# A change to a kernel

A Trainium2 kernel in raw Bass. Each change is traced through the code before it is run; then its result is given, and at the end why.

## The inputs

From the reference program:

~~~python
kernel_name = 'mk_adj_preln_d2_adj_r2_5b7474'
_drawn_inputs = setup_inputs
def setup_inputs(seed: int=0):
    np.random.seed(seed)
    _w = jnp.asarray
    def _rec_inputs():
        import jax
        import jax.numpy as jnp
        _gk = jax.random.key(seed)
        x = -0.000929 + 1 * jax.random.normal(jax.random.fold_in(_gk, 1), (4096, 128), jnp.float32)
        _w = (1.0 + jnp.arange(4096, dtype=jnp.float32)) ** (-0.5)
        _w = _w / _w.mean()
        _pij = jnp.clip(0.000976562 * _w[:, None] * _w[None, :], 0.0, 1.0)
        _a = jax.random.uniform(jax.random.fold_in(_gk, 2), (4096, 4096)) < _pij
        adj = _a.astype(jnp.int32)
        return (x, adj)
    x, adj = _rec_inputs()
    def _L0_gnn_setup():
        import jax, jax.numpy as jnp
        import numpy as np
        NEG_INF = -9000000000000000.0
        ALPHA = 0.2
        key = jax.random.key(seed)
        k1, k2, k3, k4 = jax.random.split(key, 4)
        N, F_IN, H, D = (4096, 128, 4, 32)
        h = jax.random.normal(k1, (N, F_IN), dtype=jnp.float32)
        adj = jax.random.randint(k2, (N, N), 0, 2, dtype=jnp.int32)
        W = jax.random.normal(k3, (F_IN, H * D), dtype=jnp.float32) * (1.0 / np.sqrt(F_IN))
        a = jax.random.normal(k4, (1, H, 2 * D), dtype=jnp.float32)
        return {'h': h, 'adj': adj, 'W': W, 'a': a}
    _L0_gnn_all = _L0_gnn_setup()
    _L0_gnn_in = {k: v for k, v in _L0_gnn_all.items() if k in ('W', 'a')}
    del _L0_gnn_all
    def _L1_gnn_setup():
        import jax, jax.numpy as jnp
        import numpy as np
        from jax import lax
        N = 4096
        D = 128
        CHUNK = 128
        key = jax.random.key(seed)
        k1, k2 = jax.random.split(key)
        x = jax.random.normal(k1, (N, D), dtype=jnp.float32)
        adj = jax.random.randint(k2, (N, N), 0, 2, dtype=jnp.int32)
        return {'x': x, 'adj': adj}
    _L1_gnn_all = _L1_gnn_setup()
    _L1_gnn_in = {k: v for k, v in _L1_gnn_all.items() if k in ()}
    del _L1_gnn_all
    return {'x': x, 'adj': adj, 'L0_gnn_W': _L0_gnn_in['W'], 'L0_gnn_a': _L0_gnn_in['a']}
def setup_inputs(seed=0):
    import zlib
    import numpy as np
    out = dict(_drawn_inputs(seed))
    spreads = {}
    factors = {}
    for name, (base, spread) in spreads.items():
        noise = np.random.default_rng([zlib.crc32(name.encode()), seed]).standard_normal(out[name].shape)
        drawn = base * np.exp(spread * noise) if base else spread * noise
        out[name] = jnp.asarray(drawn.astype(out[name].dtype))
    for name, factor in factors.items():
        out[name] = (out[name] * factor).astype(out[name].dtype)
    return out
~~~

## The kernel

This version passes the check below. Parts that the changes do not touch are left out, as marked.

~~~python
from contextlib import ExitStack
import concourse.bass as bass
from concourse import mybir
F32 = mybir.dt.float32
I32 = mybir.dt.int32
I16 = mybir.dt.int16
BF16 = mybir.dt.bfloat16
F16 = mybir.dt.float16
ALU = mybir.AluOpType
ACT = mybir.ActivationFunctionType
AX = mybir.AxisListType.X
P = 128
# ... lines 13 to 15 left out
class Chain:
    def __init__(self, eng, sem, base=0):
        self.eng, self.sem, self.base, self.n = eng, sem, base, 0
    def step(self, ins):
        self.n += 1
        ins.then_inc(self.sem, 1)
        self.eng.wait_ge(self.sem, self.base + self.n)
def general_path(nc, x, adj, W, a, out):
    N, D = x.shape
    H = a.shape[1]
    HD = a.shape[2] // 2
    T = N // P
# ... lines 28 to 32 left out
    with ExitStack() as top:
        def sb(name, shape, dt=F32):
            return top.enter_context(nc.sbuf_tensor(name, shape, dt))
        ps = top.enter_context(nc.psum_tensor("ps", [P, 8, 512], F32))
        ident = sb("ident", [P, P])
# ... lines 38 to 47 left out
        adjt = sb("adjt", [P, N], I32)
# ... lines 49 to 57 left out
        def layernorm(tag, load_x):
            with ExitStack() as ctx:
                def sem(name):
                    return ctx.enter_context(nc.semaphore(f"{tag}_{name}"))
# ... lines 62 to 74 left out
                def _(pool):
                    if load_x:
                        nc.gpsimd.memset(ident[:, :], 0.0).then_inc(id0, 1)
                        pool.wait_ge(id0, 1)
                        nc.gpsimd.affine_select(out=ident[:, :], in_=ident[:, :], compare_op=ALU.not_equal, fill=1.0,
                                                base=0, pattern=[[-1, P]], channel_multiplier=1).then_inc(id1, 1)
# ... lines 81 to 83 left out
                def _(dve):
                    ch = Chain(dve, chain)
# ... lines 86 to 161 left out
        def dense_attention():
            with ExitStack() as ctx:
                def sem(name):
                    return ctx.enter_context(nc.semaphore(f"g0_{name}"))
                adj_in = sem("adj_in"); x_in = sem("x_in"); chain = sem("chain"); e_ready = sem("e_ready"); p_ready = sem("p_ready")
# ... lines 167 to 169 left out
                C = T // 4
                STEPS = 2 + H * 6 + 4
# ... lines 172 to 177 left out
                def _(dve):
                    nc.vector.memset(hp[:, :], 0.0).then_inc(tile_done, 1)
                    dve.wait_ge(tile_done, 1)
                    with dve.Fori(0, T) as t:
                        ch = Chain(dve, chain, t * STEPS)
# ... lines 183 to 206 left out
                def _(act):
                    with act.Fori(0, T) as t:
                        for h in range(H):
                            act.wait_ge(e_ready, t * H + h + 1)
                            nc.scalar.activation(u[:, :], u[:, :], ACT.Exp, bias=nmax[:, h:h + 1],
                                                 accum_out=rsum[:, h:h + 1]).then_inc(p_ready, 1)
# ... lines 213 to 242 left out
        def dense_max():
            with ExitStack() as ctx:
                def sem(name):
                    return ctx.enter_context(nc.semaphore(f"g1_{name}"))
                NB = 4
                mask_in = [sem(f"mask_in{b}") for b in range(NB)]
# ... lines 249 to 252 left out
                def _(sp):
                    with sp.Fori(0, N // NB) as i:
                        for b in range(NB):
                            sp.wait_ge(copied, i * NB + NB)
                            sp.dma_start(tb[:, b, :].bitcast(I32), adj[bass.ds(i * NB + b, 1), :].broadcast_to([P, N])).then_inc(mask_in[b], 16)
                    sp.wait_ge(summed, T)
                    sp.dma_start(out_v, hn[:, :, :]).then_inc(out_done, 16)
                    sp.wait_ge(out_done, 16)
                @block.vector
                def _(dve):
                    nc.vector.memset(pooled[:, 0:NB], 0.0).then_inc(copied, NB)
                    dve.wait_ge(copied, NB)
                    with dve.Fori(0, N // NB) as i:
                        for b in range(NB):
                            dve.wait_ge(mask_in[b], i * 16 + 16)
                            nc.vector.memset(pooled[:, NB:NB + 1], 0.0)
                            nc.vector.tensor_tensor_reduce(out=u[:, :], in0=hT[:, :], in1=tb[:, b, :].bitcast(I32), scale=1.0, scalar=0.0,
                                                           op0=ALU.mult, op1=ALU.max, accum_out=pooled[:, b:b + 1]).then_inc(row_done, 1)
                            dve.wait_ge(row_done, i * NB + b + 1)
                        nc.vector.tensor_scalar(outT[:, bass.ds(i * NB, NB)], pooled[:, 0:NB], 1.0, None, ALU.mult).then_inc(copied, NB)
                        dve.wait_ge(copied, i * NB + 2 * NB)
                    for t in range(T):
                        dve.wait_ge(tr_done, t + 1)
                        nc.vector.tensor_tensor(hn[:, t, :], ps[:, t % 4, 0:D], xs[:, t, :], ALU.add).then_inc(summed, 1)
                @block.tensor
                def _(pe):
                    pe.wait_ge(copied, N + NB)
                    for t in range(T):
                        if t >= 4:
                            pe.wait_ge(summed, t - 3)
                        nc.tensor.transpose(ps[:, t % 4, 0:P], outT[:, t * P:(t + 1) * P], ident[:, :]).then_inc(tr_done, 1)
# ... lines 284 to 287 left out
def edge_batches(tiles):
# ... lines 289 to 293 left out
    cuts = [1, 2, 4, 7, 11, 16, 22, 28, tiles]
# ... lines 295 to 300 stand in the diff
        self.units = [u for b in self.batches for u in b]
        self.n, self.nb = len(self.units), len(self.batches)
        self.unit0, self.size, self.at, self.block0, self.free_after = [], [], [], [], []
# ... lines 304 to 318 left out
        for i, user in enumerate(users):
            at = sum(room[:i % 3])
# ... lines 321 to 326 left out
        for k, batch in enumerate(self.batches):
            at = 0 if k == self.nb - 1 else self.word_room
# ... lines 329 to 333 left out
        self.last = [max(i for i in range(self.n) if self.units[i][0] == t) for t in range(tiles)]
# ... lines 335 to 339 left out
def edge_path(nc, x, adj, W, a, out, top, missed):
    N, D = x.shape
    H = a.shape[1]
    HD = a.shape[2] // 2
    T = N // P
    WX = D + 2 * H
    C = N // BITS
    plan = Plan(T)
    RING = plan.ring
# ... lines 349 to 355 stand in the diff
    wh_v = wh_table.rearrange("(t p) d -> p t d", p=P)
    h1_v = h1_table.rearrange("(t p) d -> p t d", p=P)
    out_v = out.rearrange("(t p) d -> p t d", p=P)
    def sb(name, shape, dt=F32):
        return top.enter_context(nc.sbuf_tensor(name, shape, dt))
    ps = top.enter_context(nc.psum_tensor("psf", [P, 8, 512], F32))
    ident = sb("identf", [P, P])
    identb = sb("identb", [P, P], BF16)
    iota = sb("iota", [P, MAXB * P], I16)
    xs = sb("xsf", [P, T, D])
    idx = sb("idx", [P, NB], I32)
    meta = sb("meta", [P, NB, 3])
    kq = sb("kq", [P, NB])
    last_q = sb("last_q", [P, NB])
    keep = sb("keep", [P, NB])
    def edge_attention():
      with ExitStack() as ctx:
        def sbl(name, shape, dt=F32):
            return ctx.enter_context(nc.sbuf_tensor(name, shape, dt))
        def sem(name):
            return ctx.enter_context(nc.semaphore(name))
        U = max(len(b) for b in plan.batches)
        XW = max(len(b) * (b[0][3] + MW) for b in plan.batches)
        SK = max(sum(u[5] for u in b) * b[0][3] for b in plan.batches)
# ... lines 380 to 386 stand in the diff
        near = sbl("near", [P, 2, MAXB * P], I16)
        slots = sbl("slots", [P, 32], I16)
        hn = G[:, 0:T, 0:D]
        whsum = G[:, 40:44, 0:D]
# ... lines 391 to 398 stand in the diff
        qpos = sbl("qpos", [P, MAXB])
        rown = sbl("rown", [P, 1])
        X = sbl("X", [P, 2, XW])
# ... lines 402 to 404 left out
        wd = sbl("wd", [P, plan.word_room])
        wi = sbl("wi", [P, UK], I32)
# ... lines 407 to 412 left out
        jq = sbl("jq", [P, 5, SIZE])
# ... lines 414 to 419 left out
        mv = sbl("mv", [P, 8, H])
# ... lines 421 to 427 stand in the diff
        hp = sbl("hp_f", [P, U, D])
# ... lines 429 to 439 left out
        abc = OQ[:, 8:10, :].rearrange("p a b -> p (a b)")
# ... lines 441 to 447 stand in the diff
        tr0_done, hT_ready, mm0_done, whx_ready = sem("tr0_done"), sem("hT_ready"), sem("mm0_done"), sem("whx_ready")
# ... lines 449 to 466 left out
        POINTS = 4
# ... lines 468 to 485 left out
        def words_free(k, j):
            n = taken(k, j)
            return min(max([t for t in range(T) if plan.last[t] < n], default=-1) + 2, T - 1)
        assert all(taken(k, POINTS - 1) >= plan.unit0[k + 1] + len(plan.batches[k + 1]) for k in range(NBT - 1))
        @block.sync
        def _(sp):
            sp.dma_start(wx[:, 0:D], W).then_inc(w_in, 16)
# ... lines 493 to 499 stand in the diff
                g = slice(c * T // 4, (c + 1) * T // 4)
                sp.dma_start(xs[:, g, :], x_v[:, g, :]).then_inc(x_in[c], 16)
# ... lines 502 to 506 left out
        def _(pool):
            ch = Chain(pool, pchain)
            ch.step(nc.gpsimd.memset(ident[:, :], 0.0))
            nc.gpsimd.affine_select(out=ident[:, :], in_=ident[:, :], compare_op=ALU.not_equal, fill=1.0,
                                    base=0, pattern=[[-1, P]], channel_multiplier=1).then_inc(ident_ready, 1)
# ... lines 512 to 520 stand in the diff
                           allow_small_or_imprecise_dtypes=True).then_inc(consts, 1)
            nc.gpsimd.iota(slots[:, :], pattern=[[1, 32]], base=0, channel_multiplier=0,
                           allow_small_or_imprecise_dtypes=True).then_inc(consts, 1)
            nc.gpsimd.iota(rown[:, :], pattern=[[0, 1]], base=1, channel_multiplier=1,
                           allow_small_or_imprecise_dtypes=True).then_inc(consts, 1)
            nc.gpsimd.memset(avg[:, :], 1.0 / N).then_inc(consts, 1)
            ch.step(nc.gpsimd.memset(tri[:, :], 1.0))
            nc.gpsimd.affine_select(out=tri[:, :], in_=tri[:, :], compare_op=ALU.is_gt, fill=0.0,
                                    base=0, pattern=[[1, P]], channel_multiplier=-1).then_inc(consts, 1)
            pool.wait_ge(consts, NCONST)
# ... lines 531 to 543 left out
            for k in range(NBT + 4):
                for u, t in enumerate(pool_tiles(k - 2)):
                    pool.wait_ge(p_ready, k - 1)
                    at = plan.at[k - 2] + plan.off[k - 2][u]
                    n = plan.batches[k - 2][u][5]
                    g = G[:, at:at + n, 0:D].rearrange("p b (h d) -> p b h d", h=H)
                    nc.gpsimd.tensor_tensor(g, g, G[:, at:at + n, D:D + H].rearrange("p b (h o) -> p b h o", o=1).broadcast_to(
                        [P, n, H, HD]), ALU.mult).then_inc(g_pool, 1)
# ... lines 552 to 561 left out
                if tl:
                    pool.wait_ge(var1_ready, 2 * (k - 3))
                    g = slice(tl[0], tl[-1] + 1)
                    ch.step(nc.gpsimd.tensor_tensor(rstd[:, g], veps[:, g], half[:, g], ALU.pow))
# ... lines 566 to 579 stand in the diff
                    act.wait_ge(rstd0_ready, g // 2 + 1)
                for k in range(4):
                    t = 4 * g + k
                    w = ps[:, 2 + 2 * (g % 2) + k // 2, (k % 2) * WX:(k % 2 + 1) * WX]
                    nc.scalar.activation(whx[:, t, :], w, ACT.Copy, scale=rstd[:, t:t + 1]).then_inc(whx_ready, 1)
# ... lines 585 to 587 left out
            for g in range(T // 4 + 1):
                if g < T // 4:
                    act.wait_ge(tr0_done, g + 1)
                    if g >= 2:
# ... lines 592 to 614 stand in the diff
                    act.wait_ge(rstd1_ready, f)
                    if f >= 3:
# ... lines 617 to 622 left out
                if k < NBT:
                    for j in range(0, plan.size[k], 8):
                        nb = min(8, plan.size[k] - j)
                        act.wait_ge(oqt_done, oq_n[k] + j // 8 + 1)
                        nc.scalar.copy(OQ[:, plan.at[k] + j:plan.at[k] + j + nb, :],
                                       ps[:, 5 - 2 * ((oq_n[k] + j // 8) % 2), :].bitcast(BF16)[:, 0:nb * P].rearrange("p (b q) -> p b q", q=P)
                                       ).then_inc(oq_ready, 1)
                for j in plan.whole(k - 2):
# ... lines 631 to 643 stand in the diff
                    nc.scalar.copy(mwh[:, :], ps[:, 7, 0:D]).then_inc(mean_ready, 1)
                for j, t in enumerate(plan.tiles(k - 2)):
                    act.wait_ge(agg_done, t + 1)
# ... lines 647 to 664 stand in the diff
                for k in range(4):
                    last = nc.tensor.matmul(ps[:, 7, 0:D], avg[:, :], whsum[:, k, :], start=(k == 0), stop=(k == 3))
# ... lines 667 to 669 left out
            for g in range(T // 4 + 1):
# ... lines 671 to 688 left out
                if g == 2:
                    pe.wait_ge(consts, NCONST)
                    pe.wait_ge(packw_ready, BITS + 1)
                    pack(0)
            pe.wait_ge(hT_ready, T // 4)
            pe.wait_ge(whx_ready, T)
            packs = 0
            def pack_to(last):
                nonlocal packs
                while packs < last:
                    packs += 1
                    pack(packs)
            for k in range(NBT + 2):
                K = plan.batches[min(k, NBT - 1)][0][3]
                if k < NBT:
                    pe.wait_ge(x_ready, k + 1)
                    nu = len(plan.batches[k])
                    Xk = X[:, k % 2, 0:nu * (K + MW)].rearrange("p (u w) -> p u w", u=nu)
                    nc.tensor.matmul(ps[:, 2, 512 - nu:512], tri[:, :], Xk[:, :, K + 1], start=True, stop=True).then_inc(off_done, 1)
                pack_to(words_free(k, 0))
                if plan.whole(k - 2):
                    pe.wait_ge(max_ready, k - 2)
                    nblk = 0
                    for j in plan.whole(k - 2):
                        for u, unit in enumerate(plan.batches[j]):
                            for b in range(unit[5]):
                                last = nc.tensor.matmul(ps[:, 4, nblk * 12:nblk * 12 + 12], Rm[:, plan.at[j] + plan.off[j][u] + b, :],
# ... lines 716 to 719 left out
                if k < NBT:
# ... lines 721 to 730 left out
                    for j in range(0, plan.size[k], 8):
# ... lines 732 to 734 left out
                        for b in range(j, min(j + 8, plan.size[k])):
                            last = nc.tensor.transpose(ps[:, 5 - 2 * (n % 2), :].bitcast(BF16)[:, (b - j) * P:(b - j + 1) * P],
                                                       Rm[:, plan.at[k] + b, :], identb[:, :])
                        last.then_inc(oqt_done, 1)
                if k == 0:
                    means()
                pack_to(words_free(k, 1))
                pack_to(words_free(k, 2))
                if 0 <= k - 1 < NBT:
                    j = k - 1
                    Kj = plan.batches[j][0][3]
                    pe.wait_ge(e2_ready, j + 1)
                    pe.wait_ge(oq_ready, oq_n[j + 1])
                    for u, unit in enumerate(plan.batches[j]):
                        for b in range(unit[5]):
                            o = plan.off[j][u] + b
                            last = nc.tensor.matmul(ps[:, 4, u * Kj * H:(u + 1) * Kj * H], OQ[:, plan.at[j] + o, :],
                                                    E2[:, o * Kj * H:(o + 1) * Kj * H], start=(b == 0), stop=(b == unit[5] - 1))
                    last.then_inc(rowe_done, 1)
                for t in plan.tiles(k - 2):
# ... lines 755 to 757 left out
                    blocks = [plan.at[j] + plan.off[j][u] + b for j in plan.whole(k - 2)
                              for u, unit in enumerate(plan.batches[j]) if unit[0] == t for b in range(unit[5])]
                    for n, b in enumerate(blocks):
                        last = nc.tensor.matmul(ps[:, 6 + t % 2, 0:D + H], OQ[:, b, :], G[:, b, 0:D + H],
                                                start=(n == 0), stop=(n == len(blocks) - 1))
                    last.then_inc(agg_done, 1)
                pack_to(words_free(k, 3))
        @block.vector
        def _(dve):
            ch = Chain(dve, chain)
            step = ch.step
            V = nc.vector
            def mark(ins):
                ch.n += 1
                ins.then_inc(chain, 1)
                return ch.n
            def need(n):
                dve.wait_ge(chain, n)
            def apart(ins):
                n = mark(ins)
                yield
                need(n)
            def together(*stages):
                stages = list(stages)
                while stages:
                    stages = [st for st in stages if next(st, True) is None]
            def spread(ap, n, k):
# ... lines 785 to 791 stand in the diff
            for k in range(2):
                n = mark(V.tensor_tensor(wa[:, :, k, :], ab[:, :, k, :], wx[:, 0:D].rearrange("p (h d) -> p h d", h=H), ALU.mult))
            need(n)
            V.tensor_reduce(wx[:, D:D + H], wa[:, :, 1, :], AX, ALU.add).then_inc(wx_ready, 1)
            V.tensor_reduce(wx[:, D + H:D + 2 * H], wa[:, :, 0, :], AX, ALU.add).then_inc(wx_ready, 1)
            for c in range(4):
# ... lines 798 to 806 left out
                V.tensor_scalar(veps[:, g], agg[:, g, 1], EPS, None, ALU.add).then_inc(var0_ready, 1)
                for t in ts[POOL_LN:]:
                    last = V.tensor_scalar(hn[:, t, :], xs[:, t, :], agg[:, t, 0:1], 0.0, ALU.subtract, ALU.max)
                last.then_inc(c0_ready, 1)
            dve.wait_ge(consts, NCONST)
            words_at = {}
            def take_words(k, j):
                for v in range(0 if k < 0 else taken(k, j - 1), taken(k, j)):
                    t, r, F, _, GR, _ = plan.units[v]
                    b = plan.batch_of_unit[v]
                    at = plan.word_at[v]
                    dve.wait_ge(packed, t + 1)
                    words = ps[:, t % 2, :].rearrange("p (m g f) -> p f g m", g=GR, f=F)
                    for g in range(GR):
                        last = V.max(wd[:, at + g * 8:at + g * 8 + 8], words[:, r, g, :])
                        if g < GR - 1:
                            words_at[b] = mark(last)
                    last.then_inc(words_used, 1)
            def extract(k):
                batch = plan.batches[k]
                nu, K, GR = len(batch), batch[0][3], batch[0][4]
                wdk = wd[:, plan.word_at[plan.unit0[k]]:][:, 0:nu * 8 * GR].rearrange("p (u w) -> p u w", u=nu)
                dve.wait_ge(words_used, plan.unit0[k] + nu)
                yield
                need(words_at[k])
                if 8 * GR > K:
                    for q in range(K // 8):
                        for u in range(nu):
                            n = mark(V.max(wsel[:, u * K + 8 * q:u * K + 8 * q + 8], wdk[:, u, :]))
                        if q < K // 8 - 1:
                            for u in range(nu):
                                yield
                                need(n - nu + 1 + u)
                                m = mark(V.match_replace(wdk[:, u, :], wsel[:, u * K + 8 * q:u * K + 8 * q + 8],
                                                         wdk[:, u, :], 0.0))
                            yield
                            need(m)
                    yield
                    need(n)
# ... lines 846 to 852 stand in the diff
                if k >= 2:
# ... lines 854 to 871 left out
                V.tensor_reduce(Xk[:, :, K + 1], vk, AX, ALU.add).then_inc(x_ready, 1)
            def rows_of_edges(k):
# ... lines 874 to 901 left out
                V.tensor_tensor(Xb[:, 2, 0:W_], Xr[:, 0:W_], Xb[:, 1, 0:W_], ALU.subtract).then_inc(xb_ready, 1)
                made, used = {}, {}
                for p0 in range(0, nu, 2):
                    pair = range(p0, min(p0 + 2, nu))
                    for u in pair:
                        B = batch[u][5]
# ... lines 908 to 912 left out
                    for u in pair:
                        B = batch[u][5]
                        at = plan.at[k] + plan.off[k][u]
                        yield
                        need(made[u])
                        ins = V.tensor_tensor(Rm[:, at:at + B, :].rearrange("p b q -> p (b q)"), near[:, u % 2, 0:B * P],
# ... lines 919 to 922 left out
            def edges(k):
                batch = plan.batches[k]
                nu, K, S = len(batch), batch[0][3], plan.size[k]
                bl = slice(plan.block0[k], plan.block0[k] + S)
                at = slice(plan.at[k], plan.at[k] + S)
# ... lines 928 to 937 left out
                need(n)
                eqk = eq[:, k % 2, 0:S * K].rearrange("p (b k) -> p b k", b=S)
                pr = prod[:, 0:S * K].rearrange("p (b k) -> p b k", b=S)
                yield from apart(V.tensor_tensor(eqk, slots[:, 0:K].rearrange("p (o k) -> p o k", o=1).broadcast_to([P, S, K]),
# ... lines 942 to 947 stand in the diff
                need(n)
                yield from apart(V.tensor_scalar(jq[:, 3, 0:S].bitcast(I32), jq[:, 1, 0:S].bitcast(I32), C - 1, None, ALU.bitwise_and))
                yield from apart(V.scalar_tensor_tensor(out=jq[:, 4, 0:S], in0=jq[:, 2, 0:S].bitcast(I32), scalar=float(C),
                                            in1=jq[:, 3, 0:S].bitcast(I32), op0=ALU.mult, op1=ALU.add))
                V.tensor_scalar(idx[:, bl], jq[:, 4, 0:S], -float((127 + 9) * C), 0.0, ALU.add, ALU.max).then_inc(idx_ready, 1)
            def scores(k):
                K, S = plan.batches[k][0][3], plan.size[k]
                at = slice(plan.at[k], plan.at[k] + S)
# ... lines 956 to 962 left out
            def maxima(k):
# ... lines 964 to 981 left out
                V.tensor_tensor(m_[:, :, 2, :], mm, m_[:, :, 1, :], ALU.subtract).then_inc(max_ready, 1)
            def less_max(k):
                dve.wait_ge(mback_done, k)
                n0 = 0
                for j in plan.whole(k):
                    S = plan.size[j]
                    at = slice(plan.at[j], plan.at[j] + S)
# ... lines 989 to 991 left out
                    V.tensor_scalar(dq[:, at, :], dq[:, at, :], 0.0, None, ALU.min).then_inc(d_ready, 1)
                    n0 += S
            def weigh(k):
                for j in plan.whole(k):
                    dve.wait_ge(p_ready, j + 1)
                    for u, unit in enumerate(plan.batches[j]):
                        if unit[0] in pool_tiles(j):
                            continue
                        at = plan.at[j] + plan.off[j][u]
                        bl = slice(at, at + unit[5])
# ... lines 1002 to 1007 left out
            def finish(k):
                tl = plan.tiles(k)
                nt = len(tl)
# ... lines 1011 to 1019 stand in the diff
                                ag[:, 0:nt, 0:D].rearrange("p t (h d) -> p t h d", h=H),
                                den[:, 0:nt, :].rearrange("p t (h o) -> p t h o", o=1).broadcast_to([P, nt, H, HD]),
                                ALU.mult).then_inc(ag_used, 1)
# ... lines 1023 to 1028 left out
                V.tensor_scalar(mn[:, 0:nt, :], hp[:, 0:nt, :], 0.0, None, ALU.min).then_inc(elu_in, 1)
            def finish_rest(k):
                tl = plan.tiles(k)
                nt = len(tl)
# ... lines 1033 to 1047 left out
                V.tensor_scalar(veps[:, g], agg[:, g, 1], EPS, None, ALU.add).then_inc(var1_ready, 1)
                V.tensor_scalar(bias[:, g], agg[:, g, 0], -1.0, None, ALU.mult).then_inc(var1_ready, 1)
# ... lines 1050 to 1052 left out
            for k in range(NBT + 4):
# ... lines 1054 to 1057 left out
                take_words(k, 1)
                together(*when(plan.whole(k - 2), less_max, k - 2), *when(new, edges, k), *when(plan.tiles(k - 3), finish, k - 3))
# ... lines 1060 to 1069 stand in the diff
    def edge_max():
      with ExitStack() as ctx:
        def sbl(name, shape, dt=F32):
            return ctx.enter_context(nc.sbuf_tensor(name, shape, dt))
        def sem(name):
            return ctx.enter_context(nc.semaphore(name))
# ... lines 1076 to 1080 left out
        onesf = sbl("onesf", [P, P])
        Fl = sbl("Fl", [P, 3, P])
        S = sbl("S", [P, 5, P])
# ... lines 1084 to 1089 left out
        scan_done, back_done, sb_ready, ol_ready, pool_done, pool_used, out_ready, stored, miss_done, mchain = (
            sem("scan_done"), sem("back_done"), sem("sb_ready"), sem("ol_ready"), sem("pool_done"), sem("pool_used"),
            sem("out_ready"), sem("stored"), sem("miss_done"), sem("mchain"))
# ... lines 1093 to 1103 left out
        def _(act):
            for n in range(NB + 4):
                if n < NB:
                    if n >= 3:
                        act.wait_ge(fps_done, n - 2)
                    nc.scalar.activation(dg[:, n % 3, :], identb[:, :], ACT.Copy, scale=keep[:, n:n + 1]).then_inc(diag_ready, 1)
# ... lines 1110 to 1119 left out
                        act.wait_ge(pool_done, m - 3)
                    nc.scalar.copy(Sb[:, m % 4, :], ps[:, 3 + m % 2, 0:P]).then_inc(sb_ready, 1)
# ... lines 1122 to 1128 stand in the diff
                    if n >= 2:
                        pe.wait_ge(fl_ready, n - 1)
                    nc.tensor.matmul(ps[:, 7 * (n % 2), 0:P], ones[:, :], dg[:, n % 3, :], start=True, stop=True
                                     ).then_inc(fps_done, 1)
                if 0 <= n - 1 < NB:
# ... lines 1134 to 1137 left out
                    nc.tensor.transpose(ps[:, 1 + m % 2, 0:P], G1[:, m % NG, :], ident[:, :]).then_inc(tr_done, 1)
                if 0 <= n - 3 < NB:
# ... lines 1140 to 1143 left out
                    nc.tensor.transpose(ps[:, 3 + m % 2, 0:P], S[:, m % 5, :], ident[:, :]).then_inc(back_done, 1)
# ... lines 1145 to 1154 left out
        def _(dve):
            V = nc.vector
            ch = Chain(dve, mchain)
# ... lines 1158 to 1164 stand in the diff
                    dve.wait_ge(tr_done, n + 1)
                    if n >= 5:
# ... lines 1167 to 1177 left out
                if m in LASTB:
                    i = LASTB[m]
                    t, r, F, K, GR, B = plan.units[i]
                    dve.wait_ge(pool_done, m + 1)
                    o = ps[:, 5 + i % 2, 0:P]
                    if F > 1:
# ... lines 1184 to 1189 left out
                        if r == F - 1:
                            V.tensor_tensor(rows_out[:, t, :], pl[:, 0, :], xs[:, t, :], ALU.add).then_inc(out_ready, 1)
                    else:
                        V.tensor_tensor(rows_out[:, t, :], o, xs[:, t, :], ALU.add).then_inc(pool_used, 1)
        @block.sync
        def _(sp):
            for t in range(T):
                sp.wait_ge(pool_used, plan.last[t] + 1)
                if t == 0:
                    sp.wait_ge(out_ready, 1)
                sp.dma_start(out_v[:, t, :], rows_out[:, t, :]).then_inc(stored, 16)
            sp.wait_ge(stored, 16 * T)
    edge_attention()
    edge_max()
def gnn_kernel(nc, x, adj, W, a, out):
    with ExitStack() as kept:
        missed = kept.enter_context(nc.sbuf_tensor("missed", [P, 4], F32))
# ... lines 1207 to 1231 left out
~~~

## The check

Each version is built for the chip and then run in the instruction-level simulator with its race detector on. The run must end, and the outputs must be finite and agree with the reference within bounds. A version can fail by a data race, a semaphore race, a deadlock, NaN or inf, wrong values, a read of memory that it has not written, or a refusal by the build. The simulator fills memory that was never written with NaN and refuses most reads of bytes that still belong to an earlier tile.

## Change 1, to the kernel above

~~~diff
--- before.py
+++ after.py
@@ -295,6 +295,7 @@
     return [hubs[0:4], hubs[4:8]] + [[unit(t) for t in range(a, b)] for a, b in zip(cuts, cuts[1:])]
 BITS = 8
 BIG = 1e30
+WORD = 2.0 ** -25
 class Plan:
     def __init__(self, tiles):
         self.batches = edge_batches(tiles)
@@ -349,7 +350,7 @@
     NV, NB, NBT = plan.n, plan.blocks, plan.nb
     MAXB = max(g[5] for g in plan.units)
     MW = 7
-    NA = 4
+    NA = 5
     wh_table = nc.dram_tensor("wh_table", [N, WX], F32).ap()
     h1_table = nc.dram_tensor("h1_table", [N, D], F32).ap()
     x_v = x.rearrange("(t p) d -> p t d", p=P)
@@ -380,7 +381,6 @@
         UK = max(len(b) * b[0][3] for b in plan.batches)
         SIZE = max(plan.size)
         adjt = sbl("adjf", [P, NA, N // 2], I32)
-        adjb = sbl("adjb", [P, 2, N], BF16)
         Rm = sbl("Rm", [P, RING, P], BF16)
         OQ = sbl("OQ", [P, RING, P])
         G = sbl("G", [P, RING, WX])
@@ -391,8 +391,8 @@
         hTb = OQ[:, 0:8, :]
         whx = OQ[:, 24:24 + -(-T * WX // P), :].rearrange("p a b -> p (a b)")[:, 0:T * WX].rearrange("p (t w) -> p t w", w=WX)
         tri = sbl("tri", [P, P])
-        packw = sbl("packw", [P, BITS, P], BF16)
-        ones_b = sbl("ones_b", [1, P], BF16)
+        packw = sbl("packw", [P, BITS, P], F16)
+        ones_b = sbl("ones_b", [1, P], F16)
         cnum = sbl("cnum", [1, C], F16)
         avg = sbl("avg", [P, P])
         maskk = sbl("maskk", [P, BITS], I32)
@@ -421,7 +421,10 @@
         mrow = sbl("mrow", [P, U, H])
         mrem = sbl("mrem", [P, U, H])
         m3 = sbl("m3", [P, 2, U, 3, H], BF16)
-        rc = sbl("rc", [P, T, 2])
+        sums = sbl("sums", [P, T])
+        junk = sbl("junk", [P, C], BF16)
+        high = sbl("high", [P, NB])
+        totals = sbl("totals", [P, 4])
         none = sbl("none", [P, T])
         ag = sbl("ag", [P, U, D + H])
         den = sbl("den", [P, U, H])
@@ -441,7 +444,7 @@
         wa = OQ[:, 10:12, :].rearrange("p a b -> p (a b)").rearrange("p (h s d) -> p h s d", h=H, s=2)
         w_in, x_in = sem("w_in"), [sem(f"x_in{c}") for c in range(4)]
         adj_in = [sem(f"adj_in{b}") for b in range(NA)]
-        adj_bf, packed, words_used = sem("adj_bf"), sem("packed"), sem("words_used")
+        packed, words_used, words_summed = sem("packed"), sem("words_used"), sem("words_summed")
         consts, pchain, chain = sem("consts"), sem("pchain"), sem("chain")
         packw_ready, wx_ready = sem("packw_ready"), sem("wx_ready")
         var0_ready, rstd0_ready, c0_ready = sem("var0_ready"), sem("rstd0_ready"), sem("c0_ready")
@@ -493,7 +496,7 @@
             sp.dma_start(abc[:, :], a.rearrange("o h k -> o (h k)").broadcast_to([P, 2 * D])).then_inc(w_in, 16)
             def load_adj(m):
                 if m >= NA:
-                    sp.wait_ge(adj_bf, m - NA + 1)
+                    sp.wait_ge(packed, (m - NA) // 2 + 1)
                 t, c = m // 2, (m % 2) * (N // 2)
                 sp.dma_start(adjt[:, m % NA, :], adj[t * P:(t + 1) * P, c:c + N // 2]).then_inc(adj_in[m % NA], 16)
             for c in range(4):
@@ -512,9 +515,10 @@
             nc.gpsimd.memset(half[:, :], -0.5).then_inc(consts, 1)
             for k in range(BITS):
                 nc.gpsimd.memset(maskk[:, k:k + 1], (1 << (9 + k)) + C - 1).then_inc(consts, 1)
-            nc.gpsimd.iota(cnum[:, :], pattern=[[1, C]], base=0, channel_multiplier=0,
-                           allow_small_or_imprecise_dtypes=True).then_inc(consts, 1)
-            nc.gpsimd.memset(ones_b[:, :], 1.0).then_inc(consts, 1)
+            ch.step(nc.gpsimd.iota(cnum[:, :], pattern=[[1, C]], base=0, channel_multiplier=0,
+                                   allow_small_or_imprecise_dtypes=True))
+            nc.gpsimd.tensor_scalar(cnum[:, :], cnum[:, :], 2.0 ** -12, None, ALU.mult).then_inc(consts, 1)
+            nc.gpsimd.memset(ones_b[:, :], 2.0 ** -13).then_inc(consts, 1)
             nc.gpsimd.iota(qpos[:, :], pattern=[[P, MAXB]], base=0, channel_multiplier=1,
                            allow_small_or_imprecise_dtypes=True).then_inc(consts, 1)
             nc.gpsimd.iota(iota[:, :], pattern=[[1, MAXB * P]], base=1, channel_multiplier=0,
@@ -566,14 +570,9 @@
                     nc.gpsimd.tensor_tensor(bias[:, g], bias[:, g], rstd[:, g], ALU.mult).then_inc(rstd1_ready, 1)
         @block.scalar
         def _(act):
-            def convert(t):
-                for m in (2 * t, 2 * t + 1):
-                    act.wait_ge(adj_in[m % NA], 16 * (m // NA + 1))
-                    if m % 2 == 0 and t >= 2:
-                        act.wait_ge(packed, t - 1)
-                    c = (m % 2) * (N // 2)
-                    nc.scalar.activation(adjb[:, t % 2, c:c + N // 2], adjt[:, m % NA, :], ACT.Copy,
-                                         accum_out=rc[:, t, m % 2:m % 2 + 1]).then_inc(adj_bf, 1)
+            def sum_words(t):
+                act.wait_ge(packed, t + 1)
+                nc.scalar.activation(junk[:, :], ps[:, t % 2, :], ACT.Copy, accum_out=sums[:, t:t + 1]).then_inc(words_summed, 1)
             def wh_out(g):
                 act.wait_ge(mm0_done, g + 1)
                 if g % 2 == 0:
@@ -592,23 +591,21 @@
                         act.wait_ge(mm0_done, g - 1)
                     nc.scalar.copy(hTb[:, 4 * (g % 2):4 * (g % 2) + 4, :], ps[:, 6 + g % 2, :].rearrange("p (k q) -> p k q", k=4)
                                    ).then_inc(hT_ready, 1)
-                if g == 1:
-                    convert(0)
                 if g >= 1:
                     wh_out(g - 1)
                 if g >= 2:
                     store_wh(g - 2)
             store_wh(T // 4 - 1)
             nc.scalar.copy(s_all[:, :, :], whx[:, :, D + H:D + 2 * H]).then_inc(s_copied, 1)
-            converted = 0
-            def convert_to(last):
-                nonlocal converted
-                while converted < min(last, T - 1):
-                    converted += 1
-                    convert(converted)
-            convert_to(words_free(-1, POINTS - 1) + 2)
+            summed_to = -1
+            def sum_words_to(last):
+                nonlocal summed_to
+                while summed_to < last:
+                    summed_to += 1
+                    sum_words(summed_to)
+            sum_words_to(0)
             for k in range(NBT + 4):
-                convert_to(words_free(k, 0) + 2)
+                sum_words_to(words_free(k, 0))
                 f = k - 4
                 tl = plan.tiles(f)
                 if tl:
@@ -631,13 +628,13 @@
                     act.wait_ge(d_ready, j + 1)
                     bl = slice(plan.at[j], plan.at[j] + plan.size[j])
                     nc.scalar.activation(G[:, bl, D:D + H], dq[:, bl, :], ACT.Exp).then_inc(p_ready, 1)
-                convert_to(words_free(k, 1) + 2)
+                sum_words_to(words_free(k, 1))
                 f = k - 3
                 tl = plan.tiles(f)
                 if tl:
                     act.wait_ge(elu_in, f)
                     nc.scalar.activation(ex[:, 0:len(tl), :], mn[:, 0:len(tl), :], ACT.Exp).then_inc(elu_out, 1)
-                convert_to(words_free(k, 2) + 2)
+                sum_words_to(words_free(k, 2))
                 if k == 1:
                     act.wait_ge(wh_stored, 16 * (T // 4))
                     act.wait_ge(mean_done, 1)
@@ -647,18 +644,22 @@
                     if k - 3 >= 1:
                         act.wait_ge(ag_used, k - 3)
                     nc.scalar.copy(ag[:, j, :], ps[:, 6 + t % 2, 0:D + H]).then_inc(ag_ready, 1)
-                convert_to(words_free(k, 3) + 2)
+                sum_words_to(words_free(k, 3))
             for b in range(2):
                 act.wait_ge(h1_stored[b], 16 * len(range(2 - b, NBT, 2)))
         @block.tensor
         def _(pe):
             def pack(t):
-                pe.wait_ge(adj_bf, 2 * t + 2)
                 if t >= 2:
                     pe.wait_ge(words_used, plan.last[t - 2] + 1)
+                    pe.wait_ge(words_summed, t - 1)
                 o = ps[:, t % 2, :]
                 for k in range(BITS):
-                    nc.tensor.matmul(o, packw[:, k, :], adjb[:, t % 2, k * C:(k + 1) * C], start=(k == 0), stop=False)
+                    m = 2 * t + k // 4
+                    if k % 4 == 0:
+                        pe.wait_ge(adj_in[m % NA], 16 * (m // NA + 1))
+                    bits = adjt[:, m % NA, (k % 4) * C:(k % 4 + 1) * C].bitcast(F16).rearrange("p (c h) -> p c h", h=2)[:, :, 0]
+                    nc.tensor.matmul(o, packw[:, k, :], bits, start=(k == 0), stop=False)
                 nc.tensor.matmul(o, ones_b[:, :], cnum[:, :], start=False, stop=True).then_inc(packed, 1)
             def means():
                 pe.wait_ge(summed, T // 4 - 1)
@@ -785,7 +786,7 @@
                 return ap.rearrange("p (b o) -> p b o", o=1).broadcast_to([P, n, k])
             dve.wait_ge(ident_ready, 1)
             for k in range(BITS):
-                V.tensor_scalar(packw[:, k, :], ident[:, :], float(1 << (9 + k)), None, ALU.mult).then_inc(packw_ready, 1)
+                V.tensor_scalar(packw[:, k, :], ident[:, :], float(1 << (8 + k)), None, ALU.mult).then_inc(packw_ready, 1)
             V.tensor_copy(identb[:, :], ident[:, :]).then_inc(packw_ready, 1)
             dve.wait_ge(w_in, 32)
             ab = abc[:, :].rearrange("p (h s d) -> p h s d", h=H, s=2)
@@ -846,7 +847,7 @@
                     src = wsel[:, 0:nu * K].rearrange("p (u k) -> p u k", u=nu)
                 else:
                     src = wdk[:, :, 0:K]
-                yield from apart(V.tensor_copy(wi[:, 0:nu * K].rearrange("p (u k) -> p u k", u=nu), src))
+                yield from apart(V.tensor_scalar(wi[:, 0:nu * K].rearrange("p (u k) -> p u k", u=nu), src, 1.0 / WORD, None, ALU.mult))
                 cnd = cand[:, 0:nu * K * BITS]
                 yield from apart(V.tensor_tensor(cnd.rearrange("p (k b) -> p k b", b=BITS), spread(wi[:, 0:nu * K], nu * K, BITS),
                                      maskk[:, :].rearrange("p (o k) -> p o k", o=1).broadcast_to([P, nu * K, BITS]), ALU.bitwise_and))
@@ -942,6 +943,7 @@
                                      spread(kq[:, bl], S, K), ALU.is_equal))
                 yield from apart(V.tensor_tensor(pr, eqk, sel[:, :, 0:K], ALU.mult))
                 yield from apart(V.tensor_reduce(jq[:, 0, 0:S], pr, AX, ALU.add))
+                mark(V.tensor_scalar(high[:, bl].bitcast(I32), jq[:, 0, 0:S].bitcast(I32), 255 << 23, None, ALU.bitwise_and))
                 n = mark(V.tensor_copy(jq[:, 1, 0:S].bitcast(I32), jq[:, 0, 0:S]))
                 m = mark(V.tensor_scalar(jq[:, 2, 0:S].bitcast(I32), jq[:, 0, 0:S].bitcast(I32), 23, None, ALU.logical_shift_right))
                 yield
@@ -1011,9 +1013,8 @@
                 g = slice(tl[0], tl[-1] + 1)
                 if k == 1:
                     dve.wait_ge(mean_ready, 1)
-                yield from apart(V.tensor_reduce(none[:, g], rc[:, g, :], AX, ALU.add))
-                yield from apart(V.tensor_scalar(none[:, g], none[:, g], 0.0, None, ALU.is_equal))
                 dve.wait_ge(ag_ready, tl[-1] + 1)
+                mark(V.tensor_scalar(none[:, g], ag[:, 0:nt, D], 0.0, None, ALU.is_equal))
                 yield from apart(V.tensor_scalar(den[:, 0:nt, :], ag[:, 0:nt, D:D + H], 0.5, None, ALU.max))
                 yield from apart(V.reciprocal(den[:, 0:nt, :], den[:, 0:nt, :]))
                 V.tensor_tensor(hp[:, 0:nt, :].rearrange("p t (h d) -> p t h d", h=H),
@@ -1060,10 +1061,17 @@
                 take_words(k, 2)
                 together(*when(0 <= k - 1 < NBT, scores, k - 1), *when(plan.whole(k - 2), weigh, k - 2))
                 take_words(k, 3)
-            step(V.tensor_scalar(last_q[:, :], meta[:, :, 2], 0.0, None, ALU.is_gt))
-            step(V.tensor_reduce(missed[:, 0:1], last_q[:, :], AX, ALU.add))
-            step(V.tensor_reduce(missed[:, 1:2], rc[:, :, :].rearrange("p t c -> p (t c)"), AX, ALU.add))
-            step(V.tensor_tensor(missed[:, 2:3], missed[:, 1:2], missed[:, 0:1], ALU.subtract))
+            dve.wait_ge(words_summed, T)
+            n = mark(V.tensor_scalar(none[:, :], sums[:, :], 2.0 ** 24 * WORD, None, ALU.is_ge))
+            m = mark(V.tensor_scalar(sums[:, :], sums[:, :], 1.0 / (C * WORD), -(C - 1) / 2.0, ALU.mult, ALU.add))
+            mark(V.tensor_reduce(totals[:, 1:2], high[:, :], AX, ALU.add))
+            need(n)
+            mark(V.tensor_reduce(totals[:, 2:3], none[:, :], AX, ALU.add))
+            need(m)
+            n = mark(V.tensor_reduce(totals[:, 0:1], sums[:, :], AX, ALU.add))
+            need(n)
+            step(V.tensor_scalar(totals[:, 1:2], totals[:, 1:2], 1.0 / C, None, ALU.mult))
+            step(V.tensor_copy(missed[:, 0:3], totals[:, 0:3]))
             step(V.tensor_scalar(keep[:, :], kq[:, :], 0.0, None, ALU.is_gt))
             step(V.tensor_scalar(last_q[:, :], meta[:, :, 1], -1.0, None, ALU.add))
             step(V.tensor_tensor(last_q[:, :], last_q[:, :], kq[:, :], ALU.is_equal))
@@ -1122,7 +1130,7 @@
         @block.tensor
         def _(pe):
             pe.wait_ge(ones_ready, 2)
-            nc.tensor.matmul(ps[:, 6, 0:1], onesf[:, :], missed[:, 2:3], start=True, stop=True).then_inc(miss_done, 1)
+            nc.tensor.matmul(ps[:, 6, 0:3], onesf[:, :], missed[:, 0:3], start=True, stop=True).then_inc(miss_done, 1)
             for n in range(NB + 5):
                 if n < NB:
                     pe.wait_ge(diag_ready, n + 1)
@@ -1158,7 +1166,11 @@
             V.memset(ones[:, :], 1.0).then_inc(ones_ready, 1)
             V.memset(onesf[:, :], 1.0).then_inc(ones_ready, 1)
             dve.wait_ge(miss_done, 1)
-            ch.step(V.tensor_copy(missed[:, 3:4].bitcast(I32), ps[:, 6, 0:1]))
+            ch.step(V.tensor_copy(missed[:, 0:3], ps[:, 6, 0:3]))
+            ch.step(V.tensor_tensor(missed[:, 1:2], missed[:, 0:1], missed[:, 1:2], ALU.subtract))
+            ch.step(V.scalar_tensor_tensor(out=missed[:, 2:3], in0=missed[:, 0:1], scalar=2.0 ** 24, in1=missed[:, 2:3], op0=ALU.is_ge, op1=ALU.add))
+            ch.step(V.tensor_tensor(missed[:, 2:3], missed[:, 1:2], missed[:, 2:3], ALU.add))
+            ch.step(V.tensor_copy(missed[:, 3:4].bitcast(I32), missed[:, 2:3]))
             for n in range(NB + 7):
                 if n < NB:
                     dve.wait_ge(fl_ready, n + 1)
~~~

### Trace

1. The hunks in order.
- `WORD = 2**-25`; `NA` 4 to 5 (slots of `adjt`, semaphores `adj_in`).
- `adjb` goes; `packw` and `ones_b` become F16.
- `rc` goes; `sums`, `junk`, `high`, `totals` arrive.
- `adj_bf` goes; `words_summed` arrives; `load_adj` waits on `packed`.
- Pool: `cnum` scaled in place, `ones_b` is 2^-13.
- ACT: `convert` replaced by `sum_words`, which reads PSUM bank t%2.
- PE: `pack` reads `adjt` bitcast to F16.
- DVE: `packw` factor, `wi` rescaling, `high`, `none` from `ag`, the final totals.
- `edge_max`: three-column matmul into bank 6, then arithmetic on `missed`.

2. Does the adjacency view pick the right halves? `adjt[:, m % NA, (k % 4) * C:(k % 4 + 1) * C].bitcast(F16)` has 1024 halves. The rearrange with h=2 and index 0 takes 512 low halves at step 2. C = 4096/8 = 512, and one half row is 2048 ints, four groups. For k=0..3 m=2t, for k=4..7 m=2t+1. Int 1 has low half 0x0001, the fp16 subnormal 2^-24. The stride costs speed at most, not legality.

3. Are the words right? `packw` holds 2^(8+k), at most 2^15 = 32768, which fits F16; the old 2^16 would not. The product is 2^(k-16), which is 2^(9+k) in units of `WORD`. The constant part is c·2^-12 times 2^-13 = c·`WORD`. Both factors are normal F16: c has nine bits and 2^-13 lies above 2^-14. `V.tensor_scalar(wi..., 1.0 / WORD...)` returns the old integers, below 2^17. The only open point is whether the PE keeps fp16 subnormals; the Trainium skill does not say. With ordinary fp16 semantics the product is exact.

4. Do the constants still count to `NCONST`? The iota of `cnum` moves to `ch.step` on `pchain`, and the new `tensor_scalar` carries the one `consts` increment. The count is unchanged. The step's wait orders the in-place scaling after the iota. These are SBUF operands, which Pool may use.

5. Slot reuse in `adjt`. Load m=5 overwrites m=0 (tile 0) and waits `packed` >= (5-5)//2+1 = 1. Load m=6 overwrites m=1 and also waits 1. Load m=7 overwrites m=2 (tile 1) and waits 2. Load 63 overwrites 58 (tile 29) and waits 30. `packed` is raised by the last matmul of the tile; the Trainium skill (TensorE: Matmul & The Clock Gate) states that matmuls complete in program order, so the earlier reads are over. PE waits `adj_in[m % NA]` at 16·(m//5+1): m=5 waits 32 on slot 0. A slot never has two DMAs in flight, since the second waits on `packed`. The lines calling `load_adj` are left out, so whether m=4 is issued from a literal or from `NA` cannot be read.

6. Can the load and pack cycle? `pack(t)` needs half 2t+1, whose load needs `packed` >= (2t-4)//2+1 = t-1, so only tile t-2 packed. No cycle there.

7. Can ACT and PE lock? `sum_words(wf)` at point (k,j) waits `packed` >= wf+1. The old `convert(wf+2)` at that point waited `packed` >= wf+1 as well. In the other direction, `pack(wf)` needs `words_summed` >= wf-1, so ACT has summed tile wf-2. Formerly it needed `adj_bf` for tile wf, converted at the point whose bound reached wf-2. The dependencies between points are therefore identical while wf+2 stays within T-1. When wf jumps from a to a+3, both sides are at the same point: sum(a+1) needs pack(a+1), which needs sum(a-1), already done; the two then advance alternately.

8. The start. `pack(0)` sits at g==2 and needs only DMAs, `packw` and the constants behind `consts`. ACT does `sum_words_to(0)` after its prologue. `pack(1)` comes in the loop after `x_ready` 1, and batch 0 needs only tile 0's units. ACT's loop then asks for `words_free(0,0)`, which is at least 1, matched by `pack_to(words_free(0, 0))`. The prologue asks for less than before.

9. The end. The assert gives taken(NBT-2, 3) >= all units, so `words_free` is T-1 = 31 and ACT sums 32 tiles. DVE's `dve.wait_ge(words_summed, T)` is met.

10. Reuse of the PSUM banks: `pack(2)` writes bank 0 after `words_used` covers tile 0 and `words_summed` >= 1. Both readers have finished. But do ACT's Copy and DVE's `V.max` read bank t%2 together? Both wait only on `packed` >= t+1, and nothing separates them. The Trainium skill (PSUM) says a ScalarE read against a VectorE read of one bank and quadrant collides on silicon. As data ordering it is two reads with no writer, so no value depends on their order; a detector of conflicting accesses needs a write, while one modelling the bank rule would object. This suspicion stays open.

11. `junk` is written by consecutive ACT instructions with no wait. ScalarE is strict FIFO, nothing reads it, and each `sums` column is distinct. No value is at risk.

12. Does the word sum stay exact? The base is 512·511/2 = 130816, plus 512·sum of 2^k. The heaviest row has about 128 edges, so even at weight 128 the total is near 8.5M, below 2^24. Scaling by 1/(C·WORD) = 2^16 and subtracting 255.5 leaves the sum of 2^k. The flag threshold 2^24·WORD is 0.5.

13. `high` masks `jq[:, 0]` with 255<<23, leaving the exponent, which is the float 2^(9+k), or 0.0 for an empty entry. The mask is a legal 32-bit pattern, exact in fp32 too. Dividing by C gives 2^k per edge, comparable with step 12. Every batch fills its `bl`, so all NB columns are written before the reduction.

14. `none` from `ag[:, 0:nt, D]`: this column is the head 0 sum of weights. `less_max` clamps differences at 0, and the largest edge gives about exp(0)=1, so a row with edges is nonzero and an edgeless row sums zeros. It comes after `ag_ready`. The next `apart` waits a later chain count, covering `none`; `ag_used` is raised after its read too.

15. The totals: `none` reads `sums` before the in-place scaling on the same DVE, a write after read with no wait. The earlier operation streams the same columns first. `need(n)` guards `none`, `need(m)` guards `sums`, and the last `need(n)` has a count beyond the reductions into columns 1 and 2. `missed[:, 0:3]` is then filled whole before the matmul.

16. `edge_max`: the matmul writes `ps[:, 6, 0:3]`, and DVE waits `miss_done` before copying three columns. Each following step waits. Equal totals give 0, flags 0, and `missed[:, 3:4]` integer 0, as before. Total weights stay below 2^24 (about 16k edges times at most 128 is 2.1M).

17. Space: `adjb` frees 16 KiB per partition, a fifth `adjt` slot takes 8 KiB, `junk` 1 KiB and the rest little. Use falls.

18. Weighing: arithmetic, slots and semaphores close. The riskiest new access is ACT's read of bank t%2 beside DVE's; against PE it is closed by `pe.wait_ge(words_summed, t - 1)`, and against DVE it is read with read. The lesser doubts are the left-out `load_adj` calls and fp16 subnormals. The forecast is a pass, with a bank conflict as the likeliest failure.

Verdict before the run: it passes the check (chance of passing: 75 in 100).

### Result

The version failed with a data race.

~~~text
PsumBankConflict: PSUM bank conflict (core 0): Activation READ(psf) and the earlier DVE READ(psf) both use PSUM bank 0, partitions 0-31, and nothing orders them: the earlier instruction is DVE instruction #133 and engine Activation is only synchronized with DVE instructions through #101.
Prior Instruction I-3121 : DVE Max out=[dt.float32@wd_set+248:[[1216, 128], [1, 8]]] in=[dt.float32@psf_set+31:[[4096, 128], [32, 16]]]  update:S[words_used]++1
Current Instruction I-883 : ACT Activation wait:S[packed]>=1 out=[dt.bfloat16@junk_set:[[512, 128], [1, 512]], dt.float32@sums_set:[[32, 128], [1, 1]]] in=[dt.float32@psf_set:[[4096, 128], [1, 512]], 0, 1, 0] func=ActivationFunctionType.Copy  update:S[words_summed]++1
~~~

## Trying a fix

Step 10 of the trace found this fault. Activation I-883 is `sum_words(0)` and DVE I-3121 is the `V.max` in `take_words`; both read bank 0 behind `packed` alone. DVE must wait for `words_summed` before `V.max`, which orders the two readers in either bank.

~~~diff
--- before.py
+++ after.py
@@ -818,4 +818,5 @@
                     at = plan.word_at[v]
                     dve.wait_ge(packed, t + 1)
+                    dve.wait_ge(words_summed, t + 1)
                     words = ps[:, t % 2, :].rearrange("p (m g f) -> p f g m", g=GR, f=F)
                     for g in range(GR):
~~~

Each `V.max` now follows the sum of its tile, and the next sum in that bank follows `pack`, which waits on `words_used`. The new risk is a deadlock: before point (k, 1) ACT waits on `d_ready`, raised after `take_words(k, 1)`. That is safe while one point takes at most two new tiles, likely from the cuts, though `taken` is left out. The unwaited rewrites of `junk` and `sums` may also surface. A pass is more likely than not. Chance of passing: 74 in 100.

The patched version failed with a data race.

~~~text
RaceCondition: Single-core race (core 0)
WRITE(junk) without proper synchronization with prior op WRITE(junk) which is Activation instruction #51, but this WRITE is only synchronized with Activation instructions through #50.
Prior Instruction I-885 : ACT Activation wait:S[packed]>=2 out=[dt.bfloat16@junk_set:[[512, 128], [1, 512]], dt.float32@sums_set+1:[[32, 128], [1, 1]]] in=[dt.float32@psf_set+512:[[4096, 128], [1, 512]], 0, 1, 0] func=ActivationFunctionType.Copy  update:S[words_summed]++1
Current Instruction I-887 : ACT Activation wait:S[packed]>=3 out=[dt.bfloat16@junk_set:[[512, 128], [1, 512]], dt.float32@sums_set+2:[[32, 128], [1, 1]]] in=[dt.float32@psf_set:[[4096, 128], [1, 512]], 0, 1, 0] func=ActivationFunctionType.Copy  update:S[words_summed]++1
~~~

### A second try, on top of the first

The bank conflict is gone, so the first cause and patch held; a race that it hid now shows. I-885 is `sum_words(1)` and I-887 is `sum_words(2)`; both write all of `junk`. Tile 2 waits for `packed` >= 3, and `pack(2)` waited only for `words_summed` >= 1, the completion of tile 0. Nothing proves that tile 1 has finished its write, so Activation is synchronized through #50 and not through #51. The change brought the one shared `junk`, which step 11 excused by queue order. `sum_words` must wait for the previous sum; one wait there covers every tile, while a second buffer would cost space. The closing totals have a kindred overlap: `sums` is rewritten in place while the `none` comparison may still be reading it, so a wait goes there too.

~~~diff
--- before.py
+++ after.py
@@ -573,4 +573,6 @@
             def sum_words(t):
                 act.wait_ge(packed, t + 1)
+                if t >= 1:
+                    act.wait_ge(words_summed, t)
                 nc.scalar.activation(junk[:, :], ps[:, t % 2, :], ACT.Copy, accum_out=sums[:, t:t + 1]).then_inc(words_summed, 1)
             def wh_out(g):
@@ -1065,4 +1067,5 @@
             dve.wait_ge(words_summed, T)
             n = mark(V.tensor_scalar(none[:, :], sums[:, :], 2.0 ** 24 * WORD, None, ALU.is_ge))
+            need(n)
             m = mark(V.tensor_scalar(sums[:, :], sums[:, :], 1.0 / (C * WORD), -(C - 1) / 2.0, ALU.mult, ALU.add))
             mark(V.tensor_reduce(totals[:, 1:2], high[:, :], AX, ALU.add))
~~~

Before tile t, ACT has raised `words_summed` exactly t times, so the new wait asks only for its own earlier instructions and cannot deadlock. It orders every pair of `junk` writes. The wait in the totals names a count already issued. What remains is the deadlock risk of the first patch, since the run stopped at tile 2, and faults in the untested tail, such as the totals or the three-column matmul. The odds favour a pass. Chance of passing: 77 in 100.

The patched version passed the check.

The check confirms both orders together: the two bank readers and the successive `junk` writes. It did not test the extra `need(n)` in the totals alone, which no message called for, and the patched version was not run on a chip. The patches cure the bank conflict and give up letting DVE take a tile's words before ACT has summed them. Nothing reads `junk`, so the wait before each sum supplies an order that the check asks for; no output value depends on the order of those two writes.

The first cause's "DVE must wait for `words_summed`" is too strong, since the opposite order would also separate the reads. The first forecast's bound of two new tiles per point was a guess at the left-out `taken`. The second cause says that `pack(2)` "waited only for `words_summed` >= 1"; it also ran `pe.wait_ge(words_used, plan.last[t - 2] + 1)` and the `adj_in` waits, none of which follows the sum of tile 1.

## Why change 1 failed

The rule that decides the first fault is in the Trainium skill's PSUM page: two engines on one bank and quadrant collide, reads against reads included. Before the change DVE was the bank's one reader in `edge_attention`, as ACT's accumulation read `adjt`. A chip is exposed too: the page reports `PSUM_COLLISION`, status 1004 and wrong data when such reads overlap. Whether they overlap in this kernel was not run.

The second fault's rule is that issue order on one engine, matmuls on the PE apart, does not prove completion: the detector wants a wait or an explicit drain between two such writes of the same bytes, even if nobody reads them. The old `adjb` had two slots, and its wait on `packed` came after both conversions of the tile that last used the slot.

The trace in hindsight. Step 10 found the exact pair and then weighed it wrongly. It wrote "As data ordering it is two reads with no writer, so no value depends on their order" and left the matter open. The PSUM page it cites says colliding readers mostly get wrong data, so that clause is false on silicon when they overlap. Whether the check models the bank rule was open before the run; the rule itself was not.

The printed lines sufficed: `act.wait_ge(packed, t + 1)` stands beside `dve.wait_ge(packed, t + 1)`.

Step 11 saw the repeated write of `junk` and dismissed it because ScalarE is strict FIFO and nothing reads the buffer. That argues about values, while the check asks for a proven completion. The printed wait in `pack` reaches back two tiles, so it could not supply one for the tile just before.

Step 18 rightly calls the bank access the riskiest and a bank conflict the likeliest failure, yet it lets "against DVE it is read with read" stand and forecasts a pass. The counts in steps 5, 12 and 17 hold. The patched version keeps the F16 view and the totals, so the subnormal doubt did not fail the check.

To carry over. When a change gives a PSUM bank a second reader on another engine, look for waits, direct or through a third engine, that order the two readers wherever they share a quadrant; both waiting for the same matmul leaves them unordered, and the bank rule counts reads against reads. Ask the same of a scratch output that one engine rewrites, even if nobody reads it.
